# A change to a kernel

A Trainium2 kernel in Tile. Each change is traced through the code before it is run; then its result is given, and at the end why.

## The kernel

This version passes the check below. Parts that the changes do not touch are left out, as marked.

~~~python
# ... lines 1 to 5 stand in the diff
from concourse.bass import IndirectOffsetOnAxis
from concourse.masks import make_identity
from concourse._compat import with_exitstack
F32 = mybir.dt.float32
I32 = mybir.dt.int32
AF = mybir.ActivationFunctionType
OP = mybir.AluOpType
AX = mybir.AxisListType
PSUM = bass.MemoryType.PSUM
DRAM = bass.MemoryType.DRAM
P = 128
D = 256
TD = 32
GH = 4
DK = (D - TD) // GH
PROJ = D - 2 * TD
MH = 8
MD = D // MH
EPS = 1e-5
NEG = -1.0e30
LANES = 4
TE_BLOCK = 13
DEPTH = 2
QC = DK
KC = QC + GH * DK
ROW = KC + GH * DK
HV = DK + 1
ACC = GH * HV + TD
SROW = GH + ACC
def bc(ap, axis, n):
    u = ap.unsqueeze(axis)
    shape = list(u.shape)
    shape[axis] = n
    return u.to_broadcast(shape)
@with_exitstack
def gnn_mix_moe_kernel(ctx: ExitStack, tc: tile.TileContext, a, out):
    nc = tc.nc
    N = a["x"].shape[0]
    E = a["src"].shape[0]
    T = a["L0_gnn_Wk"].shape[0]
    NE, _, F = a["L0_ffn_w1"].shape
    NT = N // P + 1
    NP = NT * P
    ET = -(-E // P)
    FULL, TAIL = N // P, N % P
    rows = [P] * FULL + ([TAIL] if TAIL else [])
    NTR = len(rows)
    FC = F // P
# ... lines 54 to 59 stand in the diff
    ident = const.tile([P, P], F32, name="ident")
    make_identity(nc, ident)
    ones = const.tile([P, P], F32, name="ones")
    nc.vector.memset(ones, 1.0)
    one_c = ones[:, 0:1]
    eps_c = const.tile([P, 1], F32, name="eps_c")
    nc.vector.memset(eps_c, EPS)
    before = const.tile([P, P], F32, name="before")
    nc.gpsimd.affine_select(before, ones, pattern=[[-1, P]], compare_op=OP.is_gt, fill=0.0, base=0,
                            channel_multiplier=1)
    pcol_i = const.tile([P, 1], I32, name="pcol_i")
    nc.gpsimd.iota(pcol_i, pattern=[[0, 1]], base=0, channel_multiplier=1)
    pcol = const.tile([P, 1], F32, name="pcol")
    nc.vector.tensor_copy(pcol, pcol_i)
    spare = const.tile([P, 1], F32, name="spare")
# ... lines 75 to 83 stand in the diff
    if half:
        nc.sync.dma_start(X[:, :half, :], a["x"][:half * P, :].rearrange("(t p) d -> p t d", p=P))
    if FULL > half:
        nc.scalar.dma_start(X[:, half:FULL, :],
                            a["x"][half * P:FULL * P, :].rearrange("(t p) d -> p t d", p=P))
    if TAIL:
        nc.sync.dma_start(X[:TAIL, FULL, :], a["x"][FULL * P:, :])
    with tc.tile_pool(name="types", bufs=1) as tp:
        type_i = tp.tile([P, NP], I32, name="type_i")
        if NP > N:
            nc.gpsimd.memset(type_i[:, N:], -1)
        nt_in = a["node_type_19"]
        nc.scalar.dma_start(type_i[:, :N], bass.AP(tensor=nt_in.tensor, offset=nt_in.offset, ap=[[0, P], [1, N]]))
        nc.vector.tensor_copy(typeb, type_i)
    nc.vector.tensor_scalar(hot, typeb[:T, :], pcol[:T], None, op0=OP.is_equal)
    with tc.tile_pool(name="zero", bufs=1) as zp:
        ZT = (NP + P) // P
        z = zp.tile([P, SROW], F32, name="z")
        nc.gpsimd.memset(z[:, :GH], NEG)
        nc.gpsimd.memset(z[:, GH:], 0.0)
# ... lines 104 to 109 stand in the diff
            s = stats.tile([P, nc.vector.BN_STATS_DIM], F32, name=f"s_{name}", bufs=4)
            nc.vector.bn_stats(s, src[:, t, :])
            nc.vector.bn_aggr(mv[:, t, :], s)
        return mv
    def inverse_std(mv, name):
        r = stats.tile([P, NT], F32, name=f"r_{name}")
        nc.scalar.activation(r, mv[:, :, 1], AF.Sqrt, bias=eps_c)
        nc.vector.reciprocal(r, r)
        return r
    def transposed(dst, src, pool, name):
        p = pool.tile([P, 2, P], F32, name=name)
        for c in range(2):
            nc.tensor.transpose(p[:, c, :], src[:, c * P:(c + 1) * P], ident)
        nc.scalar.copy(dst, p)
    first = ctx.enter_context(ExitStack())
    turned = first.enter_context(tc.tile_pool(name="turned", bufs=1))
    XNT = turned.tile([P, 2, NP], F32, name="XNT")
    mv = moments(X, "x")
    rs = inverse_std(mv, "x")
    with tc.tile_pool(name="ps_t", bufs=2, space=PSUM) as ps_t:
        for t in range(NT):
            nc.vector.tensor_scalar(XN[:, t, :], X[:, t, :], mv[:, t, 0:1], rs[:, t:t + 1],
                                    op0=OP.subtract, op1=OP.mult)
            transposed(XNT[:, :, t * P:(t + 1) * P], XN[:, t, :], ps_t, "pt")
    def masked(pool, src, t, k):
        m = pool.tile([P, 2, P], F32, name="masked", bufs=8)
        nc.vector.scalar_tensor_tensor(m, bc(typeb[:, t * P:(t + 1) * P], 1, 2), float(k), src,
                                       op0=OP.is_equal, op1=OP.mult)
        return m
    with tc.tile_pool(name="wproj", bufs=1) as wp, tc.tile_pool(name="mproj", bufs=2) as mp, tc.tile_pool(
        name="ps_p", bufs=2, space=PSUM
    ) as ps_p:
        WC = DK + 2 * PROJ
        w = wp.tile([P, T, 2, WC], F32, name="w")
        b = wp.tile([T, WC], F32, name="b")
        def load_w(dst, src, eng):
            for c in range(2):
                eng.dma_start(dst[:, :, c, :], src[:, c * P:(c + 1) * P, :].rearrange("t p o -> p t o"))
        def fold(dst, src):
            nc.vector.tensor_tensor(dst, src[..., :DK], src[..., DK:2 * DK], OP.add)
            nc.vector.tensor_tensor(dst, dst, src[..., 2 * DK:3 * DK], OP.add)
            n = PROJ - 3 * DK
            nc.vector.tensor_tensor(dst[..., :n], dst[..., :n], src[..., 3 * DK:], OP.add)
        load_w(w[:, :, :, DK:DK + PROJ], a["L0_gnn_Wk"], nc.scalar)
        load_w(w[:, :, :, DK + PROJ:], a["L0_gnn_Wv"], nc.sync)
        nc.scalar.dma_start(b[:, DK:DK + PROJ], a["L0_gnn_bk"])
        nc.scalar.dma_start(b[:, DK + PROJ:], a["L0_gnn_bv"])
        with tc.tile_pool(name="wq", bufs=2) as wqp:
            bq = wqp.tile([T, PROJ], F32, name="bq", bufs=1)
            nc.scalar.dma_start(bq, a["L0_gnn_bq"])
            fold(b[:, :DK], bq)
            step = 5
            for k in range(0, T, step):
                n = min(step, T - k)
                wq = wqp.tile([P, step, 2, PROJ], F32, name="wq")
                load_w(wq[:, :n], a["L0_gnn_Wq"][k:k + n], nc.sync)
                fold(w[:, k:k + n, :, :DK].rearrange("p t c o -> p (t c) o"),
                     wq[:, :n].rearrange("p t c o -> p (t c) o"))
        for t in range(NT):
            cols = slice(t * P, (t + 1) * P)
            ps = ps_p.tile([P, 512], F32, name="ps")
            for k in range(T):
                m = masked(mp, XNT[:, :, cols], t, k)
                for c in range(2):
                    nc.tensor.matmul(ps[:, :WC], m[:, c, :], w[:, k, c, :], start=(k + c == 0), stop=False)
            nc.tensor.matmul(ps[:, :WC], hot[:, cols], b, start=False, stop=True)
            row = mp.tile([P, ROW], F32, name="row")
            nc.gpsimd.memset(row[:, DK + PROJ:KC], 0.0)
            nc.gpsimd.memset(row[:, KC + PROJ:], 0.0)
            nc.scalar.copy(row[:, :DK + PROJ], ps[:, :DK + PROJ])
            nc.scalar.copy(row[:, KC:KC + PROJ], ps[:, DK + PROJ:WC])
            nc.sync.dma_start(table[cols, :], row)
    with tc.tile_pool(name="mixw", bufs=1) as mw, tc.tile_pool(name="mix", bufs=2) as mx:
        wqkv = mw.tile([P, 2, 3, D], F32, name="wqkv")
        for i, k in enumerate(("wq", "wk", "wv")):
            nc.sync.dma_start(wqkv[:, :, i, :], a[f"L0_mix_{k}"].rearrange("(c p) o -> p c o", p=P))
        wo = mw.tile([P, 2, D], F32, name="wo")
        nc.sync.dma_start(wo, a["L0_mix_wo"].rearrange("(c p) o -> p c o", p=P))
        bkv = mw.tile([1, 2, D], F32, name="bkv")
        nc.scalar.dma_start(bkv[:, 0, :], a["L0_mix_bk"].unsqueeze(0))
        nc.scalar.dma_start(bkv[:, 1, :], a["L0_mix_bv"].unsqueeze(0))
        bo = mw.tile([1, D], F32, name="bo")
        nc.scalar.dma_start(bo, a["L0_mix_bo"].unsqueeze(0))
        bq_row = mw.tile([1, D], F32, name="bq_row")
        nc.scalar.dma_start(bq_row, a["L0_mix_bq"].unsqueeze(0))
        heads = mw.tile([P, P // MD], F32, name="heads")
        nc.gpsimd.affine_select(heads, ones[:, :P // MD], pattern=[[-MD, P // MD]], compare_op=OP.is_ge,
                                fill=0.0, base=0, channel_multiplier=1)
        nc.gpsimd.affine_select(heads, heads, pattern=[[MD, P // MD]], compare_op=OP.is_ge,
                                fill=0.0, base=MD - 1, channel_multiplier=-1)
        state = mw.tile([P, 2, P + P // MD], F32, name="state")
        def feature(dst, src, shape):
            low = mx.tile(shape, F32, name="low")
            nc.vector.tensor_scalar(low, src, 0.0, None, op0=OP.min)
            nc.scalar.activation(low, low, AF.Exp)
            nc.vector.scalar_tensor_tensor(dst, src, 0.0, low, op0=OP.max, op1=OP.add)
        with tc.tile_pool(name="ps_s", bufs=1, space=PSUM) as ps_s, tc.tile_pool(
            name="ps_kv", bufs=2, space=PSUM
        ) as ps_kv:
            acc = [ps_s.tile([P, 512], F32, name=f"acc{c}") for c in range(2)]
            for t, n in enumerate(rows):
                ps = ps_kv.tile([P, 512], F32, name="ps_kv")
                for c in range(2):
                    nc.tensor.matmul(ps, XNT[:, c, t * P:(t + 1) * P], wqkv[:, c, 1:3, :], start=(c == 0), stop=False)
                nc.tensor.matmul(ps, ones[0:1, :], bkv, start=False, stop=True)
                k = mx.tile([P, D], F32, name="k")
                feature(k, ps[:, :D], [P, D])
                v = mx.tile([P, 2, P + 1], F32, name="v")
                nc.gpsimd.memset(v[:, :, P:], 1.0)
                nc.scalar.copy(v[:, :, :P], ps[:, D:].rearrange("p (c e) -> p c e", c=2))
# ... lines 220 to 222 left out
            for c in range(2):
                nc.vector.tensor_tensor(
                    state[:, c, :P].rearrange("p (h e) -> p h e", e=MD),
                    acc[c][:, :P].rearrange("p (h e) -> p h e", e=MD), bc(heads, 2, MD), OP.mult)
                nc.vector.tensor_scalar(state[:, c, P:], heads, acc[c][:, P:P + 1], None, op0=OP.mult)
        with tc.tile_pool(name="ps_q", bufs=2, space=PSUM) as ps_q, tc.tile_pool(
            name="ps_m", bufs=2, space=PSUM
        ) as ps_m:
            for t0 in range(0, NT, 4):
                nt = min(4, NT - t0)
                cols = slice(t0 * P, (t0 + nt) * P)
                qT = mx.tile([P, 2, 4 * P], F32, name="qT")
                for c in range(2):
                    ps = ps_q.tile([P, 512], F32, name="ps_q")
                    for i in range(2):
                        nc.tensor.matmul(ps[:, :nt * P], wqkv[:, i, 0, c * P:(c + 1) * P], XNT[:, i, cols],
                                         start=(i == 0), stop=False)
                    nc.tensor.matmul(ps[:, :nt * P], bq_row[:, c * P:(c + 1) * P],
                                     bc(ones[0:1, :], 1, nt), start=False, stop=True)
                    feature(qT[:, c, :nt * P], ps[:, :nt * P], [P, nt * P])
                for j in range(nt):
                    t = t0 + j
                    ps = ps_m.tile([P, 2, P + P // MD], F32, name="ps_o")
                    for c in range(2):
                        nc.tensor.matmul(ps[:, c, :], qT[:, c, j * P:(j + 1) * P], state[:, c, :],
                                         start=True, stop=True)
                    nrm = mx.tile([P, 2, P // MD], F32, name="nrm")
                    nc.vector.tensor_scalar(nrm, ps[:, :, P:], 1e-6, None, op0=OP.add)
                    nc.vector.reciprocal(nrm, nrm)
                    o = mx.tile([P, D], F32, name="o")
                    nc.vector.tensor_tensor(
                        o.rearrange("p (c h e) -> p c h e", c=2, e=MD),
                        ps[:, :, :P].rearrange("p c (h e) -> p c h e", e=MD), bc(nrm, 3, MD), OP.mult)
                    oT = mx.tile([P, 2, P], F32, name="oT")
                    transposed(oT, o, ps_m, "ps_ot")
                    ps2 = ps_q.tile([P, D], F32, name="ps_y")
                    for c in range(2):
                        nc.tensor.matmul(ps2, oT[:, c, :], wo[:, c, :], start=(c == 0), stop=False)
                    nc.tensor.matmul(ps2, ones[0:1, :], bo, start=False, stop=True)
                    nc.vector.tensor_tensor(X[:, t, :], X[:, t, :], ps2, OP.add)
    first.close()
    edge_phase(tc, a, table, lanes, ident, before, spare, one_c, N, E, ET, INV_SQRT_DK)
    with tc.tile_pool(name="wout", bufs=1) as wp, tc.tile_pool(name="out", bufs=2) as op, tc.tile_pool(
        name="ps_out", bufs=2, space=PSUM
    ) as ps_out:
        wa = wp.tile([P, T, 2, D], F32, name="wa")
        gb = wp.tile([T, 3, D], F32, name="gb")
        for i, k in enumerate(("ba", "gamma", "beta")):
            nc.scalar.dma_start(gb[:, i, :], a[f"L0_gnn_{k}"])
        with tc.tile_pool(name="wa2", bufs=2) as wap:
            for k in range(T):
                h = wap.tile([P, 2, 2, D], F32, name="h")
                nc.sync.dma_start(h, a["L0_gnn_Wa"][k].rearrange("(i c p) o -> p i c o", i=2, p=P))
                nc.vector.tensor_tensor(wa[:, k], h[:, 0], h[:, 1], OP.add)
        Y = XN
        for t in range(NT):
            cols = slice(t * P, (t + 1) * P)
            ld = op.tile([P, 2, LANES, SROW], F32, name="ld")
            for d in range(2):
                for l in range(LANES):
                    nc.sync.dma_start(ld[:, d, l, :], lanes[d][l][cols, :])
            mm = op.tile([P, 2, GH], F32, name="mm")
            nc.vector.tensor_reduce(mm, ld[:, :, :, :GH].rearrange("p d l h -> p d h l"), AX.X, OP.max)
            wt = op.tile([P, 2, LANES, GH], F32, name="wt")
            nc.vector.tensor_tensor(wt, ld[:, :, :, :GH], bc(mm, 2, LANES), OP.subtract)
            nc.scalar.activation(wt, wt, AF.Exp, scale=INV_SQRT_DK)
            lw = ld.rearrange("p d l c -> p (d l) c")[:, :, GH:GH + GH * HV].rearrange("p k (h e) -> p k h e", e=HV)
            nc.vector.tensor_tensor(lw, lw, bc(wt.rearrange("p d l h -> p (d l) h"), 3, HV), OP.mult)
            sm = op.tile([P, 2, ACC], F32, name="sm")
            nc.vector.tensor_reduce(sm, ld[:, :, :, GH:].rearrange("p d l c -> p d c l"), AX.X, OP.add)
            sv = sm[:, :, :GH * HV].rearrange("p d (h e) -> p d h e", e=HV)
            rc = op.tile([P, 2, GH], F32, name="rc")
            nc.vector.tensor_scalar(rc, sv[:, :, :, DK], 1e-16, None, op0=OP.add)
            nc.vector.reciprocal(rc, rc)
            nv = op.tile([P, 2, GH * DK], F32, name="nv")
            nc.vector.tensor_tensor(nv.rearrange("p d (h e) -> p d h e", e=DK), sv[:, :, :, :DK], bc(rc, 3, DK),
                                    OP.mult)
            ag = op.tile([P, D], F32, name="ag")
            nc.vector.tensor_tensor(ag[:, :GH * DK], nv[:, 0], nv[:, 1], OP.add)
            nc.vector.tensor_tensor(ag[:, GH * DK:], sm[:, 0, GH * HV:], sm[:, 1, GH * HV:], OP.add)
            agT = op.tile([P, 2, P], F32, name="agT")
            transposed(agT, ag, ps_out, "ps_at")
            ps = ps_out.tile([P, D], F32, name="ps_yo")
            for k in range(T):
                m = masked(op, agT, t, k)
                for c in range(2):
                    nc.tensor.matmul(ps, m[:, c, :], wa[:, k, c, :], start=(k + c == 0), stop=False)
            nc.tensor.matmul(ps, hot[:, cols], gb[:, 0, :], start=False, stop=True)
            nc.vector.tensor_tensor(Y[:, t, :], XN[:, t, :], ps, OP.add)
        mv = moments(Y, "y")
        rs = inverse_std(mv, "y")
        for t in range(NT):
            ps = ps_out.tile([P, 2, D], F32, name="ps_gb")
            nc.tensor.matmul(ps, hot[:, t * P:(t + 1) * P], gb[:, 1:3, :], start=True, stop=True)
            nc.vector.tensor_scalar(Y[:, t, :], Y[:, t, :], mv[:, t, 0:1], rs[:, t:t + 1],
                                    op0=OP.subtract, op1=OP.mult)
# ... lines 319 to 436 stand in the diff
    TWO_PI = 2.0 * math.pi
    HI = 6.28125
    LO = TWO_PI - HI
    ROUND = 1.5 * 2.0 ** 23
    with ExitStack() as ctx:
        keep = ctx.enter_context(tc.tile_pool(name="ekeep", bufs=1))
        idx = keep.tile([P, 2, ET], I32, name="idx")
        nf = keep.tile([P, 2, ET], F32, name="nf")
        diff = keep.tile([P, 2, ET], F32, name="diff")
        lt = keep.tile([P, ET, 3], F32, name="lt")
        w3 = keep.tile([P, TD], F32, name="w3")
        b3 = keep.tile([P, TD], F32, name="b3")
        for dst, k in ((w3, "w_time"), (b3, "b_time")):
            s = a[f"L0_gnn_{k}"]
            nc.scalar.dma_start(dst, bass.AP(tensor=s.tensor, offset=s.offset, ap=[[0, P], [1, TD]]))
        nc.vector.tensor_scalar(b3, b3, math.pi / 2.0, None, op0=OP.add)
        FP, REST = E // ET, E % ET
        if E < P * ET:
            nc.vector.memset(idx, N)
        for d, k in enumerate(("dst", "src")):
            s = a[k]
            if FP:
                nc.sync.dma_start(idx[:FP, d, :], s[:FP * ET].rearrange("(p t) -> p t", t=ET))
            if REST:
                nc.sync.dma_start(idx[FP:FP + 1, d, :REST], s[FP * ET:].unsqueeze(0))
        nc.vector.tensor_copy(nf, idx)
        nc.vector.tensor_scalar(diff, nf, -1.0, spare, op0=OP.mult, op1=OP.add)
        with tc.tile_pool(name="eload", bufs=1) as lp:
            ea = a["edge_attr_5"]
            C = ea.shape[1]
            raw = lp.tile([P, ET, C], F32, name="raw")
            if E < P * ET:
                nc.gpsimd.memset(raw, 0.0)
            if FP:
                nc.scalar.dma_start(raw[:FP], ea[:FP * ET, :].rearrange("(p t) c -> p t c", t=ET))
            if REST:
                nc.scalar.dma_start(raw[FP:FP + 1, :REST, :], ea[FP * ET:, :].unsqueeze(0))
            nc.scalar.activation(lt, raw[:, :, 0:3], AF.Ln, bias=one_c)
        tep = ctx.enter_context(tc.tile_pool(name="te", bufs=2))
        rowp = ctx.enter_context(tc.tile_pool(name="erow", bufs=8))
        sp = ctx.enter_context(tc.tile_pool(name="estate", bufs=4))
        wk = ctx.enter_context(tc.tile_pool(name="ework", bufs=4))
        psl = ctx.enter_context(tc.tile_pool(name="ps_l", bufs=3, space=PSUM))
        psn = ctx.enter_context(tc.tile_pool(name="ps_n", bufs=2, space=PSUM))
        psm = ctx.enter_context(tc.tile_pool(name="ps_mg", bufs=3, space=PSUM))
        def embeddings(t):
            nb = min(TE_BLOCK, ET - t)
            te = tep.tile([P, TE_BLOCK, 3, TD], F32, name="te")
            kk = tep.tile([P, TE_BLOCK, 3, TD], F32, name="kk", bufs=1)
            tv = te[:, :nb].rearrange("p t k e -> p (t k) e")
            kv = kk[:, :nb].rearrange("p t k e -> p (t k) e")
            lv = lt[:, t:t + nb, :].rearrange("p t k -> p (t k)")
            nc.vector.tensor_tensor(tv, bc(lv, 2, TD), bc(w3, 1, 3 * nb), OP.mult)
            nc.vector.tensor_tensor(tv, tv, bc(b3, 1, 3 * nb), OP.add)
            nc.vector.tensor_scalar(kv, tv, 1.0 / TWO_PI, ROUND, op0=OP.mult, op1=OP.add)
            nc.vector.tensor_scalar(kv, kv, ROUND, None, op0=OP.subtract)
            nc.vector.scalar_tensor_tensor(tv, kv, -HI, tv, op0=OP.mult, op1=OP.add)
            nc.vector.scalar_tensor_tensor(tv, kv, -LO, tv, op0=OP.mult, op1=OP.add)
            nc.vector.tensor_scalar(tv, tv, math.pi, -math.pi, op0=OP.min, op1=OP.max)
            nc.scalar.activation(tv, tv, AF.Sin)
            return te
        def gather(t):
            ab = rowp.tile([P, 2, ROW], F32, name="ab")
            for s in range(2):
                nc.gpsimd.indirect_dma_start(
                    out=ab[:, s, :], out_offset=None, in_=table[:, :],
                    in_offset=IndirectOffsetOnAxis(ap=idx[:, 1 - s, t:t + 1], axis=0))
            return ab
        def logits(t, te, ab):
            pn = psn.tile([P, 2, P], F32, name="pn")
            neg = wk.tile([P, 2, P], F32, name="neg")
            same = wk.tile([P, 2, P], F32, name="same")
            cnt = wk.tile([P, 2], F32, name="cnt")
            junk = wk.tile([P, P], F32, name="junk", bufs=2)
            wr = wk.tile([P, 2], I32, name="wr")
            for d in range(2):
                nc.tensor.transpose(pn[:, d, :], nf[:, d, t:t + 1].to_broadcast([P, P]), ident)
            for d in range(2):
                n1 = nf[:, d, t:t + 1]
                nc.vector.tensor_scalar(neg[:, d, :], pn[:, d, :], n1, NEG, op0=OP.not_equal, op1=OP.mult)
                nc.vector.scalar_tensor_tensor(junk, pn[:, d, :], n1, before, op0=OP.is_equal, op1=OP.mult,
                                               accum_out=cnt[:, d:d + 1])
            nc.scalar.activation(same, neg, AF.Relu, bias=one_c)
            nc.vector.scalar_tensor_tensor(cnt, cnt, 1.0, diff[:, :, t], op0=OP.min, op1=OP.mult)
            nc.vector.tensor_tensor(wr, cnt, nf[:, :, t], OP.add)
            tail = bass.AP(tensor=ab.tensor, offset=ab.offset + PROJ - 3 * DK,
                           ap=[list(ab.ap[0]), [ROW, 2], [GH * DK, 3], [1, TD]])
            nc.vector.tensor_tensor(tail, tail, bc(te[:, 1:3, :], 2, 3), OP.add)
            prod = wk.tile([P, 2, GH, DK], F32, name="prod", bufs=2)
            for d in range(2):
                nc.vector.tensor_tensor(prod[:, d], ab[:, d, QC:KC].rearrange("p (h e) -> p h e", e=DK),
                                        bc(ab[:, 1 - d, :QC], 1, GH), OP.mult)
            att = wk.tile([P, 2, GH], F32, name="att")
            nc.vector.tensor_reduce(att, prod, AX.X, OP.add)
            mx = wk.tile([P, 2, GH], F32, name="mx")
            for d in range(2):
                pl = psl.tile([P, GH, P], F32, name="pl")
                for h in range(GH):
                    nc.tensor.transpose(pl[:, h, :], att[:, d, h:h + 1].to_broadcast([P, P]), ident)
                for h in range(GH):
                    nc.vector.tensor_tensor_reduce(junk, pl[:, h, :], neg[:, d, :], 1.0, 3.0 * NEG, OP.add, OP.max,
                                                   mx[:, d, h:h + 1])
            return same, wr, att, mx
        def merge(t, te, ab, same, wr, att, mx):
            lane = [lanes[d][t % LANES] for d in range(2)]
            g = sp.tile([P, 2, SROW], F32, name="g")
            for d in range(2):
                nc.gpsimd.indirect_dma_start(
                    out=g[:, d, :], out_offset=None, in_=lane[d][:, :],
                    in_offset=IndirectOffsetOnAxis(ap=idx[:, d, t:t + 1], axis=0))
# ... lines 547 to 549 left out
            for k, old in enumerate((att, g[:, :, :GH])):
                nc.vector.tensor_tensor(ex[:, k], old, new[:, :, :GH], OP.subtract)
            nc.scalar.activation(ex, ex, AF.Exp, scale=scale)
            val = wk.tile([P, 2, ACC], F32, name="val")
            vv = val[:, :, :GH * HV].rearrange("p d (h e) -> p d h e", e=HV)
            nc.vector.tensor_tensor(vv[:, :, :, :DK], ab[:, :, KC:].rearrange("p d (h e) -> p d h e", e=DK),
                                    bc(ex[:, 0], 3, DK), OP.mult)
            nc.scalar.copy(vv[:, :, :, DK], ex[:, 0])
            nc.scalar.copy(val[:, :, GH * HV:], bc(te[:, 0, :], 1, 2))
            old = g[:, :, GH:GH + GH * HV].rearrange("p d (h e) -> p d h e", e=HV)
            nc.vector.tensor_tensor(old, old, bc(ex[:, 1], 3, HV), OP.mult)
            for d in range(2):
                pm = psm.tile([P, ACC], F32, name="pm")
                nc.tensor.matmul(pm, same[:, d, :], val[:, d, :], start=True, stop=True)
                nc.vector.tensor_tensor(new[:, d, GH:], g[:, d, GH:], pm, OP.add)
            for d in range(2):
                nc.gpsimd.indirect_dma_start(
                    out=lane[d][:, :], out_offset=IndirectOffsetOnAxis(ap=wr[:, d:d + 1], axis=0),
                    in_=new[:, d, :], in_offset=None)
# ... lines 569 to 579 left out
_INS = [
    "x", "src", "dst", "edge_attr_5", "node_type_19",
# ... lines 582 to 584 left out
    "L0_ffn_gate_w", "L0_ffn_gate_b", "L0_ffn_w1", "L0_ffn_b1", "L0_ffn_w2", "L0_ffn_b2", "L0_ffn_gamma",
    "L0_ffn_beta",
]
def kernel(**inputs):
    import numpy as _np
    import concourse.bacc as _bacc
    import concourse.tile as _tile
    from concourse import mybir as _mybir
    from concourse.bass_utils import run_bass_kernel_spmd as _run
# ... lines 594 to 605 left out
~~~

## The check

Each version is built for the chip and then run in the instruction-level simulator with its race detector on. The run must end, and the outputs must be finite and agree with the reference within bounds. A version can fail by a data race, a semaphore race, a deadlock, NaN or inf, wrong values, a read of memory that it has not written, or a refusal by the build. The simulator fills memory that was never written with NaN and refuses most reads of bytes that still belong to an earlier tile. Tile gives a tile its slot at its first write; tiles of one tag take their slots in the order in which the code first writes them, while other ready work may be reordered; a deadlock over slots is found when the kernel is built.

## Change 1, to the kernel above

~~~diff
--- before.py
+++ after.py
@@ -1,5 +1,5 @@
 import math
-from contextlib import ExitStack
+from contextlib import ExitStack, nullcontext
 import concourse.bass as bass
 import concourse.tile as tile
 from concourse import mybir
@@ -54,6 +54,9 @@
     INV_SQRT_DK = 1.0 / math.sqrt(DK)
     dram = ctx.enter_context(tc.tile_pool(name="dram", bufs=1, space=DRAM))
     table = dram.tile([NP, ROW], F32, name="table")
+    JT = (2 * N - NE) // P + NE
+    zbuf = dram.tile([(JT + 1) * P, D], F32, name="zbuf")
+    ybuf = dram.tile([(JT + 1) * P, D], F32, name="ybuf")
     lanes = [[dram.tile([NP + P, SROW], F32, name=f"acc_{d}_{l}") for l in range(LANES)] for d in range(2)]
     const = ctx.enter_context(tc.tile_pool(name="const", bufs=1))
     big = ctx.enter_context(tc.tile_pool(name="big", bufs=1))
@@ -75,9 +78,11 @@
     nc.vector.tensor_scalar(spare, pcol, float(NP), None, op0=OP.add)
     X = big.tile([P, NT, D], F32, name="X")
     XN = big.tile([P, NT, D], F32, name="XN")
-    typeb = big.tile([P, NP], F32, name="typeb")
-    hot = big.tile([T, NP], F32, name="hot")
     stats = ctx.enter_context(tc.tile_pool(name="stats", bufs=1))
+    typed = ctx.enter_context(ExitStack())
+    tbig = typed.enter_context(tc.tile_pool(name="tbig", bufs=1))
+    typeb = tbig.tile([P, NP], F32, name="typeb")
+    hot = tbig.tile([T, NP], F32, name="hot")
     if NP > N:
         nc.vector.memset(X[:, FULL, :], 0.0)
     half = FULL // 2
@@ -104,6 +109,10 @@
         for d in range(2):
             for l in range(LANES):
                 nc.gpsimd.dma_start(lanes[d][l].rearrange("(t p) c -> p t c", p=P), bc(z, 1, ZT))
+        zero = zp.tile([P, D], F32, name="zero")
+        nc.gpsimd.memset(zero, 0.0)
+        nc.sync.dma_start(zbuf.rearrange("(t p) d -> p t d", p=P), bc(zero, 1, JT + 1))
+        nc.sync.dma_start(ybuf[JT * P:, :], zero)
     def moments(src, name):
         mv = stats.tile([P, NT, 2], F32, name=f"mv_{name}")
         for t in range(NT):
@@ -319,118 +328,199 @@
             nc.vector.tensor_tensor(Y[:, t, :], Y[:, t, :], ps[:, 0, :], OP.mult)
             nc.vector.tensor_tensor(Y[:, t, :], Y[:, t, :], ps[:, 1, :], OP.add)
             nc.vector.tensor_tensor(X[:, t, :], X[:, t, :], Y[:, t, :], OP.add)
-    with tc.tile_pool(name="moec", bufs=1) as mc, tc.tile_pool(name="moew", bufs=2) as mw, tc.tile_pool(
-        name="moe", bufs=2
-    ) as mo:
-        gw = mc.tile([P, 2, NE], F32, name="gw")
-        nc.sync.dma_start(gw, a["L0_ffn_gate_w"].rearrange("(c p) e -> p c e", p=P))
-        gbias = mc.tile([1, NE], F32, name="gbias")
-        nc.sync.dma_start(gbias, a["L0_ffn_gate_b"].unsqueeze(0))
+    typed.close()
+    ROUND = 1.5 * 2.0 ** 23
+    with tc.tile_pool(name="moec", bufs=1) as mc, tc.tile_pool(name="moew", bufs=1) as mw:
+        w2 = mw.tile([P, NE, FC, D], F32, name="w2")
+        for e in range(NE):
+            nc.scalar.dma_start(w2[:, e], a["L0_ffn_w2"][e].rearrange("(c p) o -> p c o", p=P))
+        b1 = mc.tile([P, FC, NE], F32, name="b1")
         b2 = mc.tile([NE, D], F32, name="b2")
         nc.sync.dma_start(b2, a["L0_ffn_b2"])
-        b1r = mc.tile([NE, F], F32, name="b1r")
-        nc.sync.dma_start(b1r, a["L0_ffn_b1"])
-        b1 = mc.tile([P, FC, NE], F32, name="b1")
-        gam = mc.tile([P, 2, D], F32, name="gam")
-        for i, k in enumerate(("gamma", "beta")):
-            src = a[f"L0_ffn_{k}"]
-            nc.scalar.dma_start(gam[:, i, :], bass.AP(tensor=src.tensor, offset=src.offset, ap=[[0, P], [1, D]]))
-        iota_i = mc.tile([P, NE], I32, name="iota_i")
-        nc.gpsimd.iota(iota_i, pattern=[[1, NE]], base=0, channel_multiplier=0)
-        iota = mc.tile([P, NE], F32, name="iota")
-        nc.vector.tensor_copy(iota, iota_i)
-        late = mc.tile([P, NE], F32, name="late")
-        nc.vector.tensor_scalar(late, iota, float(-NE), None, op0=OP.add)
+        wt = [mc.tile([P, NT], F32, name=f"wt{k}") for k in range(2)]
+        pos = [mc.tile([P, NT], I32, name=f"pos{k}") for k in range(2)]
+        owner = mc.tile([1, JT], I32, name="owner")
         ACCM = XN
-        XNT = mc.tile([P, 2, NP], F32, name="ZT")
-        mv = moments(X, "z")
-        rs = inverse_std(mv, "z")
-        L = mc.tile([P, NT, NE], F32, name="L")
-        with tc.tile_pool(name="ps_g", bufs=2, space=PSUM) as ps_g:
+        with tc.tile_pool(name="gate", bufs=1) as gp, tc.tile_pool(name="gate2", bufs=2) as g2, tc.tile_pool(
+            name="ps_g", bufs=2, space=PSUM
+        ) as ps_g, tc.tile_pool(name="ps_r", bufs=1, space=PSUM) as ps_r:
+            gw = gp.tile([P, 2, NE], F32, name="gw")
+            nc.sync.dma_start(gw, a["L0_ffn_gate_w"].rearrange("(c p) e -> p c e", p=P))
+            gbias = gp.tile([1, NE], F32, name="gbias")
+            nc.sync.dma_start(gbias, a["L0_ffn_gate_b"].unsqueeze(0))
+            b1r = gp.tile([NE, F], F32, name="b1r")
+            nc.sync.dma_start(b1r, a["L0_ffn_b1"])
+            iota_i = gp.tile([P, JT], I32, name="iota_i")
+            nc.gpsimd.iota(iota_i, pattern=[[1, JT]], base=0, channel_multiplier=0)
+            iota = gp.tile([P, JT], F32, name="iota")
+            nc.vector.tensor_copy(iota, iota_i)
+            late = gp.tile([P, NE], F32, name="late")
+            nc.vector.tensor_scalar(late, iota[:, :NE], float(-NE), None, op0=OP.add)
+            mv = moments(X, "z")
+            rs = inverse_std(mv, "z")
+            L = gp.tile([P, NT, NE], F32, name="L")
             for c in range(FC):
                 ps = ps_g.tile([P, NE], F32, name="ps_b1")
                 nc.tensor.transpose(ps, b1r[:, c * P:(c + 1) * P], ident[:NE, :NE])
                 nc.scalar.copy(b1[:, c, :], ps)
             for t in range(NT):
-                cols = slice(t * P, (t + 1) * P)
                 nc.vector.tensor_scalar(ACCM[:, t, :], X[:, t, :], mv[:, t, 0:1], rs[:, t:t + 1],
                                         op0=OP.subtract, op1=OP.mult)
-                transposed(XNT[:, :, cols], ACCM[:, t, :], ps_g, "ps_zt")
+                zT = g2.tile([P, 2, P], F32, name="zT")
+                transposed(zT, ACCM[:, t, :], ps_g, "ps_zt")
                 ps = ps_g.tile([P, NE], F32, name="ps_gl")
                 for c in range(2):
-                    nc.tensor.matmul(ps, XNT[:, c, cols], gw[:, c, :], start=(c == 0), stop=False)
+                    nc.tensor.matmul(ps, zT[:, c, :], gw[:, c, :], start=(c == 0), stop=False)
                 nc.tensor.matmul(ps, ones[0:1, :], gbias, start=False, stop=True)
                 nc.scalar.copy(L[:, t, :], ps)
             S3 = [P, NT, NE]
             tops, hots = [], []
             for i in range(2):
-                top = mc.tile([P, NT], F32, name=f"top{i}")
+                top = gp.tile([P, NT], F32, name=f"top{i}")
                 nc.vector.tensor_reduce(top, L, AX.X, OP.max)
-                at = mc.tile(S3, F32, name="at")
+                at = gp.tile(S3, F32, name="at")
                 nc.vector.tensor_tensor(at, L, bc(top, 2, NE), OP.is_equal)
                 nc.vector.tensor_tensor(at, at, bc(late, 1, NT), OP.mult)
-                first = mc.tile([P, NT], F32, name="first")
+                first = gp.tile([P, NT], F32, name="first")
                 nc.vector.tensor_reduce(first, at, AX.X, OP.min)
-                h = mc.tile(S3, F32, name=f"h{i}")
+                h = gp.tile(S3, F32, name=f"h{i}")
                 nc.vector.tensor_tensor(h, bc(late, 1, NT), bc(first, 2, NE), OP.is_equal)
                 if i == 0:
                     nc.vector.scalar_tensor_tensor(L, h, NEG, L, op0=OP.mult, op1=OP.add)
                 tops.append(top)
                 hots.append(h)
-            e2 = mc.tile([P, NT], F32, name="e2")
-            nc.vector.tensor_tensor(e2, tops[1], tops[0], OP.subtract)
-            nc.scalar.activation(e2, e2, AF.Exp)
-            w1_ = mc.tile([P, NT], F32, name="w1_")
-            nc.vector.tensor_scalar(w1_, e2, 1.0, None, op0=OP.add)
-            nc.vector.reciprocal(w1_, w1_)
-            nc.vector.tensor_tensor(e2, e2, w1_, OP.mult)
-            G = mc.tile(S3, F32, name="G")
-            nc.vector.tensor_tensor(G, hots[0], bc(w1_, 2, NE), OP.mult)
-            nc.vector.tensor_tensor(hots[1], hots[1], bc(e2, 2, NE), OP.mult)
+            nc.vector.tensor_tensor(wt[1], tops[1], tops[0], OP.subtract)
+            nc.scalar.activation(wt[1], wt[1], AF.Exp)
+            nc.vector.tensor_scalar(wt[0], wt[1], 1.0, None, op0=OP.add)
+            nc.vector.reciprocal(wt[0], wt[0])
+            nc.vector.tensor_tensor(wt[1], wt[1], wt[0], OP.mult)
+            pick = gp.tile(S3, F32, name="pick")
+            nc.vector.tensor_tensor(pick, hots[0], hots[1], OP.add)
+            past = gp.tile([P, NT], F32, name="past")
+            nc.vector.memset(past, 0.0)
+            if NP > N:
+                live = gp.tile([P, 1], F32, name="live")
+                nc.vector.tensor_scalar(live, pcol, float(TAIL), None, op0=OP.is_lt)
+                nc.vector.tensor_scalar(pick[:, FULL, :], pick[:, FULL, :], live, None, op0=OP.mult)
+                away = gp.tile([P, 1], F32, name="away")
+                nc.vector.tensor_scalar(away, pcol, float(TAIL), None, op0=OP.is_ge)
+                nc.vector.scalar_tensor_tensor(past[:, FULL:], pcol, float(JT * P), away, op0=OP.add, op1=OP.mult)
+            pv = pick.rearrange("p t e -> p (t e)")
+            rank = ps_r.tile([P, NT, NE], F32, name="rank")
+            nc.tensor.matmul(rank.rearrange("p t e -> p (t e)"), before, pv, start=True, stop=True)
+            total = ps_r.tile([P, NT, NE], F32, name="total")
+            nc.tensor.matmul(total.rearrange("p t e -> p (t e)"), ones, pv, start=True, stop=True)
+            run = [gp.tile([P, NT + 1, NE], F32, name=f"run{i}") for i in range(2)]
+            nc.vector.memset(run[0][:, 0, :], 0.0)
+            nc.vector.tensor_copy(run[0][:, 1:, :], total)
+            src, dst, step = run[0], run[1], 1
+            while step <= NT:
+                nc.vector.tensor_copy(dst[:, :step, :], src[:, :step, :])
+                nc.vector.tensor_tensor(dst[:, step:, :], src[:, step:, :], src[:, :NT + 1 - step, :], OP.add)
+                src, dst, step = dst, src, 2 * step
+            nt_e = [gp.tile([P, NE + 1], F32, name=f"nt{i}") for i in range(2)]
+            nc.vector.memset(nt_e[0][:, 0:1], 0.0)
+            nc.vector.tensor_scalar(nt_e[0][:, 1:], src[:, NT, :], 1.0 / P, (P - 1.0) / P - 0.5 + 0.5 / P,
+                                    op0=OP.mult, op1=OP.add)
+            nc.vector.tensor_scalar(nt_e[0][:, 1:], nt_e[0][:, 1:], ROUND, None, op0=OP.add)
+            nc.vector.tensor_scalar(nt_e[0][:, 1:], nt_e[0][:, 1:], ROUND, None, op0=OP.subtract)
+            sa, sb, step = nt_e[0], nt_e[1], 1
+            while step <= NE:
+                nc.vector.tensor_copy(sb[:, :step], sa[:, :step])
+                nc.vector.tensor_tensor(sb[:, step:], sa[:, step:], sa[:, :NE + 1 - step], OP.add)
+                sa, sb, step = sb, sa, 2 * step
+            ends = gp.tile([P, JT, NE], F32, name="ends")
+            nc.vector.tensor_tensor(ends, bc(sa[:, 1:], 1, JT), bc(iota, 2, NE), OP.is_le)
+            own = gp.tile([P, JT], F32, name="own")
+            nc.vector.tensor_reduce(own, ends, AX.X, OP.add)
+            nc.vector.tensor_scalar(owner, own[0:1, :], float(NE - 1), None, op0=OP.min)
+            base = gp.tile(S3, F32, name="base")
+            nc.vector.tensor_tensor(base, src[:, :NT, :], rank, OP.add)
+            first = gp.tile([P, NE], F32, name="first_e")
+            nc.vector.tensor_scalar(first, sa[:, :NE], float(P), None, op0=OP.mult)
+            nc.vector.tensor_tensor(base, base, bc(first, 1, NT), OP.add)
+            for k in range(2):
+                at = gp.tile(S3, F32, name="at")
+                nc.vector.tensor_tensor(at, hots[k], base, OP.mult)
+                ra = gp.tile([P, NT], F32, name="ra")
+                nc.vector.tensor_reduce(ra, at, AX.X, OP.add)
+                if NP > N:
+                    nc.vector.tensor_scalar(ra[:, FULL:], ra[:, FULL:], live, None, op0=OP.mult)
+                    nc.vector.tensor_tensor(ra[:, FULL:], ra[:, FULL:], past[:, FULL:], OP.add)
+                nc.vector.tensor_copy(pos[k], ra)
+            for t in range(NT):
+                for k in range(2):
+                    s = nc.gpsimd.indirect_dma_start(
+                        out=zbuf[:, :], out_offset=IndirectOffsetOnAxis(ap=pos[k][:, t:t + 1], axis=0),
+                        in_=ACCM[:, t, :], in_offset=None)
+                    tc.declare_no_dep(s.ins, group="zrows", reason="rows of one place each")
+                    tc.add_to_no_dep_group("zrows", s.ins)
+            G = gp.tile(S3, F32, name="G")
+            nc.vector.tensor_tensor(G, hots[0], bc(wt[0], 2, NE), OP.mult)
+            nc.vector.tensor_tensor(hots[1], hots[1], bc(wt[1], 2, NE), OP.mult)
             nc.vector.tensor_tensor(G, G, hots[1], OP.add)
             for t in range(NT):
-                ps = ps_g.tile([NE, P], F32, name="ps_gt")
+                ps = ps_g.tile([NE, P], F32, name="ps_b1")
                 nc.tensor.transpose(ps, G[:, t, :], ident)
-                gT = mo.tile([NE, P], F32, name="gT")
+                gT = g2.tile([NE, P], F32, name="gT")
                 nc.scalar.copy(gT, ps)
                 ps2 = ps_g.tile([P, D], F32, name="ps_zt")
                 nc.tensor.matmul(ps2, gT, b2, start=True, stop=True)
                 nc.vector.tensor_tensor(ACCM[:, t, :], ACCM[:, t, :], ps2, OP.add)
-        with tc.tile_pool(name="ps_h", bufs=4, space=PSUM) as ps_h, tc.tile_pool(
-            name="ps_e", bufs=3, space=PSUM
-        ) as ps_e:
-            for e in range(NE):
-                w1 = mw.tile([P, 2, F], F32, name="w1")
-                nc.sync.dma_start(w1, a["L0_ffn_w1"][e].rearrange("(c p) f -> p c f", p=P))
-                w2 = mw.tile([P, FC, D], F32, name="w2")
-                nc.sync.dma_start(w2, a["L0_ffn_w2"][e].rearrange("(c p) o -> p c o", p=P))
-                for t0 in range(0, NT, 4):
-                    nt = min(4, NT - t0)
-                    cols = slice(t0 * P, (t0 + nt) * P)
-                    hT = mo.tile([P, FC, 4 * P], F32, name="hT")
-                    for f in range(FC):
-                        ps = ps_h.tile([P, 512], F32, name="ps_h")
-                        for c in range(2):
-                            nc.tensor.matmul(ps[:, :nt * P], w1[:, c, f * P:(f + 1) * P], XNT[:, c, cols],
-                                             start=(c == 0), stop=(c == 1))
-                        nc.scalar.activation(hT[:, f, :nt * P], ps[:, :nt * P], AF.Relu, bias=b1[:, f, e:e + 1])
-                    for j in range(nt):
-                        t = t0 + j
-                        ps = ps_e.tile([P, D], F32, name="ps_e")
-                        for f in range(FC):
-                            nc.tensor.matmul(ps, hT[:, f, j * P:(j + 1) * P], w2[:, f, :],
-                                             start=(f == 0), stop=(f == FC - 1))
-                        nc.vector.scalar_tensor_tensor(ACCM[:, t, :], ps, G[:, t, e:e + 1], ACCM[:, t, :],
-                                                       op0=OP.mult, op1=OP.add)
-        mv = moments(ACCM, "f")
-        rs = inverse_std(mv, "f")
-        for t, n in enumerate(rows):
-            y = mo.tile([P, D], F32, name="y")
-            nc.vector.tensor_scalar(y, ACCM[:, t, :], mv[:, t, 0:1], rs[:, t:t + 1], op0=OP.subtract, op1=OP.mult)
-            nc.vector.tensor_tensor(y, y, gam[:, 0, :], OP.mult)
-            nc.vector.tensor_tensor(y, y, gam[:, 1, :], OP.add)
-            nc.vector.tensor_tensor(y, y, X[:, t, :], OP.add)
-            nc.sync.dma_start(out[t * P:t * P + n, :], y[:n, :])
+        with tc.tile_pool(name="moe", bufs=3) as mo, tc.tile_pool(name="ps_x", bufs=2, space=PSUM) as ps_x, tc.tile_pool(
+            name="ps_h", bufs=3, space=PSUM
+        ) as ps_h, tc.tile_pool(name="ps_e", bufs=3, space=PSUM) as ps_e:
+            last = {}
+            def tile_owner(eng, j):
+                with tc.issue_after(last[eng, j - 2]) if j > 1 else nullcontext():
+                    return getattr(nc, eng).value_load(owner[0:1, j:j + 1], min_val=0, max_val=NE - 1)
+            for j in range(JT):
+                ep, ea, es = (tile_owner(eng, j) for eng in ("tensor", "scalar", "sync"))
+                w1 = mo.tile([P, 2, F], F32, name="w1")
+                last["sync", j] = nc.sync.dma_start(w1, a["L0_ffn_w1"][bass.ds(es, 1)].rearrange("e (c p) f -> p (e c) f", p=P)).ins
+                zr = mo.tile([P, D], F32, name="zr")
+                nc.sync.dma_start(zr, zbuf[j * P:(j + 1) * P, :])
+                zT = mo.tile([P, 2, P], F32, name="zT")
+                p = ps_x.tile([P, 2, P], F32, name="ps_xt")
+                for c in range(2):
+                    nc.tensor.transpose(p[:, c, :], zr[:, c * P:(c + 1) * P], ident)
+                nc.vector.tensor_copy(zT, p)
+                ps = ps_h.tile([P, FC, P], F32, name="ps_h")
+                hT = mo.tile([P, FC, P], F32, name="hT")
+                for f in range(FC):
+                    for c in range(2):
+                        nc.tensor.matmul(ps[:, f, :], w1[:, c, f * P:(f + 1) * P], zT[:, c, :], start=(c == 0), stop=(c == 1))
+                    last["scalar", j] = nc.scalar.activation(hT[:, f, :], ps[:, f, :], AF.Relu,
+                                                             bias=b1[:, f, bass.ds(ea, 1)]).ins
+                py = ps_e.tile([P, D], F32, name="ps_e")
+                for f in range(FC):
+                    last["tensor", j] = nc.tensor.matmul(
+                        py, hT[:, f, :], w2[:, bass.ds(ep, 1), f, :].rearrange("p e o -> p (e o)"),
+                        start=(f == 0), stop=(f == FC - 1)).ins
+                y = mo.tile([P, D], F32, name="y")
+                nc.vector.tensor_copy(y, py)
+                nc.scalar.dma_start(ybuf[j * P:(j + 1) * P, :], y)
+            gam = mc.tile([P, 2, D], F32, name="gam")
+            for i, k in enumerate(("gamma", "beta")):
+                src = a[f"L0_ffn_{k}"]
+                nc.scalar.dma_start(gam[:, i, :], bass.AP(tensor=src.tensor, offset=src.offset, ap=[[0, P], [1, D]]))
+            for t, n in enumerate(rows):
+                for k in range(2):
+                    yb = mo.tile([P, D], F32, name="yb")
+                    nc.gpsimd.indirect_dma_start(
+                        out=yb, out_offset=None, in_=ybuf[:, :],
+                        in_offset=IndirectOffsetOnAxis(ap=pos[k][:, t:t + 1], axis=0))
+                    nc.vector.scalar_tensor_tensor(ACCM[:, t, :], yb, wt[k][:, t:t + 1], ACCM[:, t, :],
+                                                   op0=OP.mult, op1=OP.add)
+            mv = moments(ACCM, "f")
+            rs = inverse_std(mv, "f")
+            for t, n in enumerate(rows):
+                y = mo.tile([P, D], F32, name="y")
+                nc.vector.tensor_scalar(y, ACCM[:, t, :], mv[:, t, 0:1], rs[:, t:t + 1], op0=OP.subtract, op1=OP.mult)
+                nc.vector.tensor_tensor(y, y, gam[:, 0, :], OP.mult)
+                nc.vector.tensor_tensor(y, y, gam[:, 1, :], OP.add)
+                nc.vector.tensor_tensor(y, y, X[:, t, :], OP.add)
+                nc.sync.dma_start(out[t * P:t * P + n, :], y[:n, :])
 def edge_phase(tc, a, table, lanes, ident, before, spare, one_c, N, E, ET, scale):
     nc = tc.nc
     NP = table.shape[0]
~~~

### Trace

1. Hunks in order.
- Import: adds `nullcontext`.
- DRAM: new `zbuf`, `ybuf`, each [(JT+1)·128, 256], `JT = (2*N - NE)//P + NE`.
- SBUF: `typeb`, `hot` move to pool `tbig`, closed by `typed.close()` before the MoE.
- Zero fill: all of `zbuf` and the last tile of `ybuf`, from tile `zero`.
- MoE: the dense expert loop becomes routed. Resident `w2`; PSUM pools `ps_g`, `ps_r`; matmuls `rank`, `total`; prefix sums; `pos`, `owner`; scatters into `zbuf` under `declare_no_dep`; a JT loop with register offsets; gathers from `ybuf`.

2. Sizes. N, NE, F and T are not printed. `node_type_19` suggests T = 19. The old `ps_e` loop and the new `ps_h.tile([P, FC, P])` take FC = F/128 from the inputs. No SBUF total can be formed.

3. PSUM banks, gate stage. `ps_g` has tags `ps_b1`, `ps_zt`, `ps_gl`, each bufs 2: 6 banks. The old tag `ps_gt` is folded into `ps_b1` ([NE,128], 512 B, one bank). `ps_r` has `rank` and `total`, bufs 1: 2 banks if NT·NE ≤ 512. Total 8. Expert stage: `ps_x` 2 + `ps_h` 3 + `ps_e` 3 = 8 banks if FC ≤ 4. The printed counts fit.

4. Tags with bufs 1 in `gp`. `at` is allocated for i = 0, 1 and again for k = 0, 1; each is last read by a `tensor_reduce` before the next is written. The tile with name "first" is read by the `h` line before the second one is written; the later Python variable `first` uses tag `first_e`. `ra` is consumed by `tensor_copy(pos[k], ra)`. No slot cycle arises. `hots[1]` is scaled in place only after `at = hots[k] * base` has read it, in code order.

5. What `before` holds. `affine_select(before, ones, pattern=[[-1, P]], compare_op=OP.is_gt, fill=0.0, base=0, channel_multiplier=1)` keeps 1 where p − j > 0. The `heads` lines confirm this reading: p − 32j ≥ 0 and 31 − p + 32j ≥ 0. So before[p, j] = 1 for j < p.

6. The rank. The Trainium skill, "TensorE: Matmul & The Clock Gate", states that a matmul computes lhsT transposed times rhs. With `matmul(rank, before, pv)`, rank[m] = Σ_k before[k, m]·pick[k], the count of picks in partitions k > m. Question: does counting later rows instead of earlier rows break the placement? For an expert picked by partitions 3, 7, 90 of a tile the ranks are 2, 1, 0. They are distinct and cover 0..count−1, so the order is reversed but the slots are a bijection. Dead rows have `pick` multiplied by `live` beforehand and add nothing.

7. Prefix over tiles. `run[0]` = [0, total_0, …, total_{NT−1}]. With NT = 3 and totals 5, 2, 4: start [0,5,2,4]; step 1 gives [0,5,7,6]; step 2 gives [0,5,7,11]; step 4 > 3 ends. `src[:, t]` is the exclusive prefix and `src[:, NT]` the count. Every `dst` is fully written by the copy and the add, so no unwritten entry is read.

8. Tiles per expert. The constant is 127/128 − 0.5 + 1/256 = 0.49609. Count 0 gives 0.496, rounds to 0; count 1 gives 0.5039, rounds to 1; count 128 gives 1.496, rounds to 1; count 129 gives 1.504, rounds to 2. This is ceil(c/128). The ROUND add and subtract are separate fp32 writes. The bound: Σ ceil(c_e/128) is largest when each expert wastes 127 rows, giving (2N − NE)//128 + NE = JT. All live positions lie below JT·128.

9. Owner. `ends[j, e] = sa[e+1] <= j`; the sum counts experts finished by tile j. With tile counts 2, 0, 1: sa[1:] = 2, 2, 3; j = 0, 1 give 0; j = 2 gives 2; j ≥ 3 gives 3, clamped by `min` with NE − 1. The value stays inside `max_val=NE - 1`. `owner` is written once, before any `value_load`.

10. Dead rows. `past[:, FULL:] = (pcol + JT*P) * away`, shape [128,1] since NT = FULL + 1. For p ≥ TAIL both `pos[0]` and `pos[1]` become JT·128 + p, at most (JT+1)·128 − 1, in bounds. NP > N always holds, because NT = N//128 + 1; at least one partition of tile FULL is dead for every N.

11. The scatters. Each `indirect_dma_start(out=zbuf...)` is followed by `declare_no_dep(s.ins, group="zrows")` and `add_to_no_dep_group`, so the 2·NT scatters carry no data dependency among themselves. Within one DMA the indices are unique (steps 6, 10). Across DMAs, live rows are unique too: a token's two experts differ since `L` gets NEG at the first pick. Question: does the stated reason "rows of one place each" hold for t = FULL? There k = 0 writes `ACCM[p, FULL, :]` to row JT·128 + p for p ≥ TAIL, and k = 1 writes the same row for the same p. Two DMAs write the same DRAM bytes, and the printed lines remove the write-after-write edge between them. Both come from the GpSimd queue, but the Trainium skill, "DMA: Bandwidth & Descriptors", states that two DMAs through the same engine or queue are not ordered and only the completion semaphore orders them. No line between the two waits on the first: `ACCM[:, FULL, :]` and `pos` are only read. The data are equal, so values are unharmed, but the two writes are unordered accesses to the same memory.

12. Other edges on `zbuf`. The zero fill is not in group "zrows", so the scatters keep their dependency on it. The loads `zr <- zbuf[j*P:(j+1)*P]` are outside the group and follow the scatters. Padding rows hold the zero fill. The later in-place `ACCM += ps2` is ordered after the scatter's read of that tile as a tracked write-after-read.

13. Expert loop. Per tile j: `ps[:, f, :]` groups run one after another; each `start=(c == 0)` clears the bank's bits after the previous group has finished, and the data stay, per the Trainium skill, "PSUM — Partial Sum Buffer". The Relu reads and the next group's matmuls share a bank of one tile, which Tile serializes. The register offsets sit on SBUF `b1`, `w2` and DRAM `w1`, with fp32 element steps. Whether a register-held bias address is accepted, the Trainium skill does not say. `issue_after(last[eng, j-2])` points backwards only, so it forms no cycle.

14. Gathers. `ybuf` rows 0..JT·128−1 are written by the loop, the last tile by `zero`; dead rows gather zeros. If TAIL = 0, tile FULL is outside `rows` and `moments` reads `ACCM[:, FULL]` as written in the gate stage. `b2` enters once through `gT`, matching the old sum.

15. Weighing. Routing arithmetic, bounds and printed bank counts close. A build refusal over SBUF space or register operands is possible but does not follow from printed numbers. The unordered double write of step 11 occurs for every N and on every schedule. The forecast is a data race on the spare rows of `zbuf` between the two scatters of tile FULL.

Verdict before the run: it fails with a data race (chance of passing: 30 in 100).

### Result

The version failed with a data race.

~~~text
RaceCondition: Single-core race (core 0)
WRITE(zbuf_58) without proper synchronization with prior op WRITE(zbuf_58) that updates DMASW4_49 to 9792, but this WRITE only waited on DMASW4_49 >= 9776. Both are SDMA packets (numbered per (queue, engine) ring, over the whole run, in the order their producers registered them): prior is packet #4892 on SWDGE queue 0 (qPoolDynamic) engine 5; current is packet #4893 on SWDGE queue 0 (qPoolDynamic) engine 5: same ring (engine 5), but no packet from #4892 up to (not including) #4893 carries DMB or WB, and a bit on the later packet itself orders nothing before it. Remedy: DMB or WB on the earlier [cut]
Prior Instruction I-69897 :  PL DMACopy wait:S[DMASW4_49]>=9776 out=[dt.float32@zbuf_58_set:[[256, 8320], [1, 256]]] in=[dt.float32@XN_92_set+6144:[[6400, 128], [1, 256]], dt.int32@pos0_69265_set+24:[[25, 128], [1, 1]], R[Pool_last_index_69895]] queue=qPoolDynamic mode=Copy oob_is_err=True cce_op=AluOpType.bypass single_packet=False ant_dge_precooked=False  update:S[DMASW4_49]+=16
Current Instruction I-69900 :  PL DMACopy wait:S[DMASW5_49]>=9776 out=[dt.float32@zbuf_58_set:[[256, 8320], [1, 256]]] in=[dt.float32@XN_92_set+6144:[[6400, 128], [1, 256]], dt.int32@pos1_69266_set+24:[[25, 128], [1, 1]], R[Pool_last_index_69898]] queue=qPoolDynamic mode=Copy oob_is_err=True cce_op=AluOpType.bypass single_packet=False ant_dge_precooked=False  update:S[DMASW5_49]+=16
~~~

## Trying a fix

Step 11 found this fault. The two writes of `zbuf_58` are I-69897 through `pos0` and I-69900 through `pos1`, both reading XN at +6144 = 24·256, tile 24. Repair: scatter only the live rows. Nothing reads the spare rows of `zbuf`, so this needs no extra buffer.

~~~diff
--- before.py
+++ after.py
@@ -449,9 +449,9 @@
                     nc.vector.tensor_tensor(ra[:, FULL:], ra[:, FULL:], past[:, FULL:], OP.add)
                 nc.vector.tensor_copy(pos[k], ra)
-            for t in range(NT):
+            for t, n in enumerate(rows):
                 for k in range(2):
                     s = nc.gpsimd.indirect_dma_start(
-                        out=zbuf[:, :], out_offset=IndirectOffsetOnAxis(ap=pos[k][:, t:t + 1], axis=0),
-                        in_=ACCM[:, t, :], in_offset=None)
+                        out=zbuf[:, :], out_offset=IndirectOffsetOnAxis(ap=pos[k][:n, t:t + 1], axis=0),
+                        in_=ACCM[:n, t, :], in_offset=None)
                     tc.declare_no_dep(s.ins, group="zrows", reason="rows of one place each")
                     tc.add_to_no_dep_group("zrows", s.ins)
~~~

With `rows` the last scatter covers only TAIL partitions, and live tokens hold distinct places, so no two members of "zrows" write the same bytes. Dead rows still gather the zeroed last tile of `ybuf`. The partial scatter uses the partition slice of both operands. The remaining risk is a later fault that the race hid, in the register-indexed expert loop or in edges that the no-dependency group may drop for the `zr` loads. Chance of passing: 75 in 100.

The patched version passed the check.

The run confirms that the race is gone and that the routed experts pass with only the live rows scattered; the patched version was not run on a chip. The patch cures the fault: the double write no longer exists, and the scatters stay free of data dependencies among themselves. It gives up only writes to unread spare rows. Taking the scatters out of "zrows" would instead have left Tile to order them one after another; that was not run.

## Why change 1 failed

The deciding rule comes from the Trainium skill, "DMA: Bandwidth & Descriptors": the same queue or engine does not order a later DMA's write after an earlier DMA's write; the order that a kernel author has is a wait on the first DMA's completion semaphore. Before the change the printed expert stage kept its tokens in SBUF tiles and scattered nothing, so Tile's tracked edges covered its writes.

On a chip the writes would be unordered too, but by the code both carry the same bytes, to rows past those that the `zr` loads read, so only the checker objects.

The trace in hindsight. Step 11 decided it: it tested "rows of one place each" at t = FULL, with the row that step 10 had computed. Step 2 guessed T from the name `node_type_19`, and step 3 left the bank counts conditional on unprinted NE and FC. The value of T stays unprinted, but the build settles the doubts over space and operands: the kernel fit in SBUF and PSUM, and the register-held bias and weight offsets of step 13 were accepted. The message supplies NT = 25 and JT = 64. The patched version keeps the rank, prefix and owner lines, so steps 6 to 9 held in the simulator.

To carry over. When DMAs that write one buffer are released from ordering with `declare_no_dep`, work out which bytes each of them writes, for an indirect scatter from the destination index of every partition, including padding rows sent to a spare tile. Check that no two of them write the same bytes unless something else, such as a wait on the first one's completion semaphore, orders the two.
